# A change to a kernel

A Trainium2 kernel in raw Bass. Each change is traced through the code before it is run; then its result is given, and at the end why.

## The reference

~~~python
import numpy as np
import jax
import jax.numpy as jnp
def _softmax(x, axis=-1):
    return jax.nn.softmax(x, axis=axis)
def _gelu(x):
    return jax.nn.gelu(x, approximate=True)
def _silu(x):
    return jax.nn.silu(x)
def _sigmoid(x):
    return jax.nn.sigmoid(x)
def _layernorm(x, axis=-1, eps=1e-05):
    m = jnp.mean(x, axis=axis, keepdims=True)
    v = jnp.var(x, axis=axis, keepdims=True)
    return (x - m) / jnp.sqrt(v + eps)
def _scatter_add(tgt, idx, src, axis=0):
    return tgt.at[idx].add(src)
def _segment_sum(src, seg, n):
    return jax.ops.segment_sum(src, seg, n)
kernel_name = 'mk_adj_preln_d1_adj_r2_953be4'
def setup_inputs(seed: int=0):
    np.random.seed(seed)
    _w = jnp.asarray
    def _rec_inputs():
        import jax
        import jax.numpy as jnp
        _gk = jax.random.key(seed)
        x = -0.0005207 + 1.001 * jax.random.normal(jax.random.fold_in(_gk, 1), (8192, 128), jnp.float32)
        _a = jax.random.bernoulli(jax.random.fold_in(_gk, 2), 0.00195312, (8192, 8192))
        adj = _a.astype(jnp.int32)
        return (x, adj)
    x, adj = _rec_inputs()
    def _L0_gnn_setup():
        import jax, jax.numpy as jnp
        import numpy as np
        ALPHA = 0.2
        key = jax.random.key(seed)
        k1, k2, k3, k4 = jax.random.split(key, 4)
        N, Fin, Fout = (4096, 128, 128)
        h = jax.random.normal(k1, (N, Fin), dtype=jnp.float32)
        adj = jax.random.randint(k2, (N, N), 0, 2, dtype=jnp.int32)
        wlim = np.sqrt(6.0 / (Fin + Fout)).astype(np.float32)
        W = jax.random.uniform(k3, (Fin, Fout), dtype=jnp.float32, minval=-wlim, maxval=wlim)
        alim = np.sqrt(6.0 / (2 * Fout + 1)).astype(np.float32)
        a = jax.random.uniform(k4, (2 * Fout, 1), dtype=jnp.float32, minval=-alim, maxval=alim)
        return {'h': h, 'adj': adj, 'W': W, 'a': a}
    _L0_gnn_all = _L0_gnn_setup()
    _L0_gnn_in = {k: v for k, v in _L0_gnn_all.items() if k in ('W', 'a')}
    del _L0_gnn_all
    return {'x': x, 'adj': adj, 'L0_gnn_W': _L0_gnn_in['W'], 'L0_gnn_a': _L0_gnn_in['a']}
def reference(x, adj, L0_gnn_W, L0_gnn_a):
    import jax
    import jax.numpy as jnp
    def _L0_gnn_ref(h, adj, W, a):
        import jax, jax.numpy as jnp
        import numpy as np
        ALPHA = 0.2
        Fout = W.shape[1]
        Wh = h @ W
        a1, a2 = (a[:Fout, 0], a[Fout:, 0])
        f1 = Wh @ a1
        f2 = Wh @ a2
        e = jax.nn.leaky_relu(f1[:, None] + f2[None, :], negative_slope=ALPHA)
        e = jnp.where(adj == 0, -jnp.inf, e)
        attention = jax.nn.softmax(e, axis=1)
        h_prime = attention @ Wh
        return h_prime
    h = jnp.maximum(_layernorm(x, axis=-1), 0.0)
    x = x + _L0_gnn_ref(h, adj, L0_gnn_W, L0_gnn_a)
    return x
_drawn_inputs = setup_inputs
def setup_inputs(seed=0):
    import zlib
    import numpy as np
    out = dict(_drawn_inputs(seed))
    spreads = {}
    factors = {}
    for name, (base, spread) in spreads.items():
        noise = np.random.default_rng([zlib.crc32(name.encode()), seed]).standard_normal(out[name].shape)
        drawn = base * np.exp(spread * noise) if base else spread * noise
        out[name] = jnp.asarray(drawn.astype(out[name].dtype))
    for name, factor in factors.items():
        out[name] = (out[name] * factor).astype(out[name].dtype)
    return out
~~~

## The kernel

This version passes the check below. Parts that the changes do not touch are left out, as marked.

~~~python
from contextlib import ExitStack
import concourse.bass as bass
from concourse import mybir
ALU = mybir.AluOpType
ACT = mybir.ActivationFunctionType
AX_X = mybir.AxisListType.X
F32 = mybir.dt.float32
F16 = mybir.dt.float16
BF16 = mybir.dt.bfloat16
F8 = mybir.dt.float8e5
I32 = mybir.dt.int32
P = 128
PACK = 4
BANK = 512
CHUNK = PACK * BANK
SLOPE = 0.2
EPS = 1e-5
LOW = 2048.0
TOP = 16384.0
NEG = 3.0e38
SCORE_SCALE = 256.0
ROUND = 12288.0
HALF = 2.0 ** -11
CLAMP = 4000.0
F2_LIMIT = 15.0
SPREAD_LIMIT = 14.0
WH_LIMITS = (2.0 ** -8, 2.0 ** 6)
def gat_kernel(nc, x, adj, W, a, out):
    N, D = x.shape
    Fo = W.shape[1]
    NB = N // P
    NQ = NB // PACK
    NC = N // CHUNK
    QC = CHUNK // (P * PACK)
    GC = PACK * NC
    TMP = 4
    NX = 4
    E1 = Fo + 1
    WC = Fo + 2
    assert D == P and Fo == P and N % CHUNK == 0 and 2 * WC * 2 == WC * 4
    with ExitStack() as ctx:
        def sb(name, shape, dt):
            return ctx.enter_context(nc.sbuf_tensor(name, shape, dt))
        def ps(name, shape, dt):
            return ctx.enter_context(nc.psum_tensor(name, shape, dt))
        def sem(name):
            return ctx.enter_context(nc.semaphore(name))
        x_sb = sb("x_sb", [P, NB, D], F32)
        wh = sb("wh", [P, NB, WC], F32)
# ... lines 50 to 52 left out
        f2row = sb("f2row", [P, N], F32)
# ... lines 54 to 58 left out
        ident = sb("ident", [P, P], F32)
# ... lines 60 to 62 left out
        mean = sb("mean", [P, NB], F32)
        rstd = sb("rstd", [P, NB], F32)
        small = sb("small", [P, 4, NB], F32)
        low = sb("low", [P, 1], F32)
        norms = sb("norms", [P, 1], F32)
        lim = sb("lim", [P, 3], F32)
        glim = sb("glim", [P, 3], F32)
        gs = sb("gs", [P, 8], F32)
        flag = sb("flag", [P, 1], I32)
        f1q = sb("f1q", [P, NB], F32)
        f1c = sb("f1c", [P, 2], F32)
        us = sb("us", [P, NB], F32)
        vs = sb("vs", [P, NB], F32)
        U = sb("U", [P, NB], F32)
        V = sb("V", [P, NB], F32)
        Ul = sb("Ul", [P, NB], F32)
        Vl = sb("Vl", [P, NB], F32)
        num = sb("num", [P, 2, E1], F32)
        inv = sb("inv", [P, 2], F32)
        tmp = sb("tmp", [P, TMP, PACK, E1], F32)
# ... lines 83 to 86 left out
        acc = ps("acc", [P, 4, BANK], F32)
        stage = ps("stage", [P, 4, BANK], F32)
        s = {n: sem(n) for n in (
            "x_loaded0", "x_loaded1", "x_loaded2", "x_loaded3", "w_loaded", "a_loaded",
            "adj_loaded0", "adj_loaded1", "adj_loaded2", "adj_loaded3",
            "ident_zero", "ident_ready", "chunk_read", "rows_done", "out_stored",
            "dve_step", "act_step", "limits_ready", "limits_reduced", "flag_ready",
            "sqrt_ready", "var_ready", "rstd_ready", "xn_ready", "xn_odd_ready", "xt_ready", "ht_ready", "whp_ready", "wh_ready",
            "rowp_ready", "row_ready", "wtp_ready", "wt_ready", "wap_ready", "wx_ready",
            "factors_ready", "norms_ready", "bound_ready", "row_even", "act_masks", "exps_ready", "exparg_ready", "scaled_ready", "high_ready", "pos_ready", "neg_ready",
            "f1_ready", "transposed", "evacuated", "masks_ready", "masks_used", "sums_ready", "first_term",
            "term_ready", "g_step", "g_shift", "g_probs", "g_tp", "g_t", "g_sums")}
        adj_loaded = [s[f"adj_loaded{c}"] for c in range(NC)]
        x_loaded = [s[f"x_loaded{c}"] for c in range(NX)]
        x_dram = x.rearrange("(q p s) d -> p q (s d)", p=P, s=PACK)
        out_dram = out.rearrange("(q p s) d -> p q (s d)", p=P, s=PACK)
        adj_dram = adj.rearrange("(q p s) (c k) -> q s c p k", p=P, s=PACK, k=CHUNK)
        xq = x_sb[:].rearrange("p (q s) d -> p q (s d)", s=PACK)
        XP = NQ // NX
        htb = ht[:].rearrange("p t c -> p (t c)")[:, 0:N].rearrange("p (t k) -> p t k", k=P)
        xn = wh[:].rearrange("p t c -> p (t c)")[:, 0:N].rearrange("p (t k) -> p t k", k=P)
        squares = f2row[:, 0:P]
        stats = f2row[:, P:P + 6 * NB].rearrange("p (t k) -> p t k", k=6)
        f2q = f2row[:].rearrange("p (q k s) -> p q s k", k=P, s=PACK)
        dropv = drop[:].rearrange("p a b -> p (a b)")
        scorev = score[:].rearrange("p a b -> p (a b)")
# ... lines 113 to 119 left out
        def _(sp):
# ... lines 121 to 129 left out
            def load(q, r, c):
                sp.dma_start(adj_sb[:, c, :], adj_dram[q, r, c]).then_inc(adj_loaded[c], 16)
# ... lines 132 to 137 left out
            with sp.Fori(1, NQ) as q:
                for r in range(PACK):
# ... lines 140 to 142 left out
                    if r == 1:
                        sp.wait_ge(s["rows_done"], q * PACK)
                        sp.dma_start(out_dram[:, q - 1, :], xq[:, q - 1, :]).then_inc(s["out_stored"], 16)
            sp.wait_ge(s["rows_done"], NB)
            sp.dma_start(out_dram[:, NQ - 1, :], xq[:, NQ - 1, :]).then_inc(s["out_stored"], 16)
            sp.wait_ge(s["out_stored"], 16 * NQ)
        @block.gpsimd
        def _(pool):
            nc.gpsimd.memset(ident[:], 0.0).then_inc(s["ident_zero"], 1)
            pool.wait_ge(s["ident_zero"], 1)
            nc.gpsimd.affine_select(out=ident[:], in_=ident[:], compare_op=ALU.not_equal, fill=1.0, base=0,
                                    pattern=[[-1, P]], channel_multiplier=1).then_inc(s["ident_ready"], 1)
            for k in range(NX):
                pool.wait_ge(s["rstd_ready"], k + 1)
                for t in range(k * NB // NX + 1, (k + 1) * NB // NX, 2):
                    ins = nc.gpsimd.tensor_scalar(xn[:, t, :], x_sb[:, t, :], mean[:, t:t + 1],
                                                  rstd[:, t:t + 1], ALU.subtract, ALU.mult)
                    if t % PACK == PACK - 1:
                        ins.then_inc(s["xn_odd_ready"], 1)
            pool.wait_ge(s["limits_ready"], 1)
            pool.wait_ge(s["bound_ready"], 1)
            nc.gpsimd.partition_all_reduce(glim[:], lim[:], P,
                                           bass.bass_isa.ReduceOp.max).then_inc(s["limits_reduced"], 1)
            pool.wait_ge(s["flag_ready"], 1)
            fast = pool.value_load(flag[0:1, 0:1], min_val=0, max_val=1)
            with pool.If(fast):
                pool.wait_ge(s["factors_ready"], 1)
                for k in range(2 * NQ):
                    sl, c = slice(k // 2 * PACK, (k // 2 + 1) * PACK), (vs, us)[k % 2]
                    if k >= TMP:
                        pool.wait_ge((s["neg_ready"], s["pos_ready"])[k % 2], (k - TMP) // 2 + 1)
                    nc.gpsimd.tensor_tensor(tmp[:, k % TMP], wh[:, sl, 0:E1],
                                            c[:, sl].unsqueeze(2).to_broadcast([P, PACK, E1]),
                                            ALU.mult).then_inc(s["scaled_ready"], 1)
            with pool.Else():
                pass
        @block.tensor
        def _(pe):
            pe.wait_ge(s["ident_ready"], 1)
            pe.wait_ge(s["w_loaded"], 16)
            nc.tensor.transpose(acc[:, 0, 0:P], wx[:, 0:Fo], ident[:]).then_inc(s["wtp_ready"], 1)
            pe.wait_ge(s["wt_ready"], 1)
            pe.wait_ge(s["a_loaded"], 16)
            nc.tensor.matmul(acc[:, 1, 0:2], wt[:], a_sb[:], start=True, stop=True).then_inc(s["wap_ready"], 1)
            for q in range(NQ + 1):
                if q < NQ:
                    pe.wait_ge(s["xn_ready"], q + 1)
                    pe.wait_ge(s["xn_odd_ready"], q + 1)
                    if q >= 2:
                        pe.wait_ge(s["ht_ready"], q - 1)
                    for r in range(PACK):
                        mm = nc.tensor.transpose(stage[:, q % 2, r * P:(r + 1) * P], xn[:, q * PACK + r, :],
                                                 ident[:])
                    mm.then_inc(s["xt_ready"], 1)
                if q >= 1:
                    g = q - 1
                    if g == 0:
                        pe.wait_ge(s["wx_ready"], 1)
                    pe.wait_ge(s["ht_ready"], g + 1)
                    if g >= 2:
                        pe.wait_ge(s["wh_ready"], g - 1)
                    for r in range(PACK):
                        o = acc[:, 2 * (g % 2) + r // 2, (r % 2) * 256:(r % 2) * 256 + WC]
                        mm = nc.tensor.matmul(o, htb[:, g * PACK + r, :], wx[:], start=(r % 2 == 0),
                                              stop=(r % 2 == 1), skip_group_check=True)
                    mm.then_inc(s["whp_ready"], 1)
            def rows(done):
                for q in range(NQ):
                    if q >= 4:
                        pe.wait_ge(s["row_ready"], done + q - 3)
                    for r in range(PACK):
                        t = q * PACK + r
                        mm = nc.tensor.transpose(acc[:, q % 4, r * P:(r + 1) * P],
                                                 wh[:, t, Fo + 1:WC].to_broadcast([P, P]), ident[:])
                    mm.then_inc(s["rowp_ready"], 1)
            pe.wait_ge(s["wh_ready"], NQ)
            rows(0)
            pe.wait_ge(s["flag_ready"], 1)
            fast = pe.value_load(flag[0:1, 0:1], min_val=0, max_val=1)
            def transposes(n, b, first=False):
                pe.wait_ge(s["chunk_read"], n + 1)
                if not (first and b < 4):
                    pe.wait_ge(s["evacuated"], n - 3)
                for k in range(QC):
                    mm = nc.tensor.transpose(stage[:, b % 4, k * P:(k + 1) * P],
                                             code[:, b % 4, :].bitcast(F32)[:, k * P:(k + 1) * P], ident[:])
                mm.then_inc(s["transposed"], 1)
            def products(n, b, rb, odd, first=False):
                pe.wait_ge(s["masks_ready"], n + 1)
                if b % 2:
                    pe.wait_ge(s["act_masks"], odd)
                c, parity = b % NC, (b // NC) % 2
                if first and b == 0:
                    pe.wait_ge(s["row_ready"], NQ)
                if c == 0 and not (first and b < 2 * NC):
                    pe.wait_ge(s["rows_done"], rb - 1)
                for k in range(QC):
                    for r in range(PACK):
                        t = (c * QC + k) * PACK + r
                        w = slice((r * QC + k) * P, (r * QC + k + 1) * P)
                        if first and rb == 0 and r == 0:
                            pe.wait_ge(s["neg_ready"], c * QC + k + 1)
                            pe.wait_ge(s["pos_ready"], c * QC + k + 1)
                        st, sp_ = (c == 0 and k == 0 and r == 0), (c == NC - 1 and k == QC - 1 and r == PACK - 1)
                        nc.tensor.matmul(acc[:, 2 * parity, 0:2 * E1], mpos[:, b % 2, w], posv[:, t, :, 0:E1],
                                         start=st, stop=sp_)
                        mm = nc.tensor.matmul(acc[:, 2 * parity + 1, 0:2 * E1], mneg[:, b % 2, w],
                                              negv[:, t, :, 0:E1], start=st, stop=sp_)
                mm.then_inc(s["masks_used"], 1)
            with pe.If(fast):
                transposes(0, 0, first=True)
                for b in range(GC):
                    if b == NC - 1:
                        transposes(NC, NC, first=True)
                    products(b, b, b // NC, b // 2 + 1, first=True)
                    ahead = 1 if b < NC - 1 else 2
                    transposes(b + ahead, b + ahead, first=True)
# ... lines 260 to 262 left out
                        products(q * GC + b, b, q * PACK + b // NC, q * (GC // 2) + b // 2 + 1)
                for b in range(GC):
                    if b < GC - 2:
                        transposes((NQ - 1) * GC + b + 2, b + 2)
                    products((NQ - 1) * GC + b, b, (NQ - 1) * PACK + b // NC, (NQ - 1) * (GC // 2) + b // 2 + 1)
            with pe.Else():
                rows(NQ)
                with pe.Fori(0, NB) as t:
                    pe.wait_ge(s["g_probs"], t + 1)
                    for q in range(NQ):
                        if q >= 4:
                            pe.wait_ge(s["g_t"], t * NQ + q - 3)
                        for r in range(PACK):
                            mm = nc.tensor.transpose(stage[:, q % 4, r * P:(r + 1) * P], expoq[:, q, r, :], ident[:])
                        mm.then_inc(s["g_tp"], 1)
                        pe.wait_ge(s["g_t"], t * NQ + q + 1)
                        for r in range(PACK):
                            mm = nc.tensor.matmul(acc[:, 0, 0:Fo], probtv[:, q % 4, r * P:(r + 1) * P],
                                                  wh[:, q * PACK + r, 0:Fo], start=(q == 0 and r == 0),
                                                  stop=(q == NQ - 1 and r == PACK - 1))
                    mm.then_inc(s["g_sums"], 1)
        @block.scalar
        def _(act):
# ... lines 286 to 291 left out
            def root(k):
                sl = slice(k * NB // NX, (k + 1) * NB // NX)
                act.wait_ge(s["var_ready"], k + 1)
                nc.scalar.activation(small[:, 1, sl], small[:, 0, sl], ACT.Sqrt).then_inc(s["sqrt_ready"], 1)
            root(0)
            for q in range(NQ + 1):
                if q % XP == 0 and q // XP + 1 < NX:
                    root(q // XP + 1)
                if q < NQ:
                    act.wait_ge(s["xt_ready"], q + 1)
                    nc.scalar.activation(htb[:, q * PACK:(q + 1) * PACK, :],
                                         stage[:, q % 2, :].rearrange("p (t k) -> p t k", k=P),
                                         ACT.Relu).then_inc(s["ht_ready"], 1)
                if q >= 1:
                    g = q - 1
                    act.wait_ge(s["whp_ready"], g + 1)
                    o = wh[:, g * PACK:(g + 1) * PACK, :].rearrange("p (b r) c -> p b r c", b=2)
                    i = acc[:, 2 * (g % 2):2 * (g % 2) + 2, :].rearrange("p b (r c) -> p b r c", r=2)[:, :, :, 0:WC]
                    for b in range(2):
                        mm = nc.scalar.activation(o[:, b], i[:, b], ACT.Copy)
                    mm.then_inc(s["wh_ready"], 1)
            def rows(done, **how):
                for q in range(NQ):
                    act.wait_ge(s["rowp_ready"], done + q + 1)
                    nc.scalar.activation(f2q[:, q], acc[:, q % 4, :].rearrange("p (s k) -> p s k", k=P), ACT.Copy,
                                         **how).then_inc(s["row_ready"], 1)
            rows(0, scale=SCORE_SCALE, bias=ROUND)
            act.wait_ge(s["flag_ready"], 1)
            fast = act.value_load(flag[0:1, 0:1], min_val=0, max_val=1)
            with act.If(fast):
                act.wait_ge(s["exparg_ready"], 1)
                for k, o in enumerate((us, vs, U, V)):
                    ins = nc.scalar.activation(o[:], small[:, k, :], ACT.Exp)
                ins.then_inc(s["exps_ready"], 1)
                def high_parts(k):
                    q, parts = k // 2, (negv, posv)[k % 2]
                    act.wait_ge(s["scaled_ready"], k + 1)
                    nc.scalar.activation(parts[:, q * PACK:(q + 1) * PACK, 0, 0:E1], tmp[:, k % TMP],
                                         ACT.Copy, scale=1.0 / LOW).then_inc(s["high_ready"], 1)
                def odd_masks(n, b):
                    return (n - b) // 2 + b // 2 + 1
                turned = act.alloc_register("transposed_count")
                masked = act.alloc_register("masks_ready_count")
                def evacuate(n, b, looped=False):
                    if looped or n >= 3:
                        if b % 2:
                            act.wait_ge(s["act_masks"], odd_masks(n, b) - 1)
                    if looped:
                        act.wait_ge(s["transposed"], turned)
                        act.wait_ge(s["masks_ready"], masked)
                        act.reg_add(turned, turned, 1)
                        act.reg_add(masked, masked, 1)
                    else:
                        act.wait_ge(s["transposed"], n + 1)
                        if n >= 2:
                            act.wait_ge(s["masks_ready"], n - 1)
                    nc.scalar.activation(
                        codet[:, b % 2, :].rearrange("p (s w) -> p s w", s=PACK),
                        stage[:, b % 4, :].bitcast(F8).rearrange("p (w s) -> p s w", s=PACK),
                        ACT.Sign).then_inc(s["evacuated"], 1)
                def act_mask(n, b, first=False):
                    act.wait_ge(s["evacuated"], n + 1)
                    if not (first and b < 2):
                        act.wait_ge(s["masks_used"], n - 1)
                    nc.scalar.activation(mneg[:, b % 2, :], codet[:, b % 2, :], ACT.Relu, scale=-1.0
                                         ).then_inc(s["act_masks"], 1)
                def first_term(rb, parity, t):
                    act.wait_ge(s["masks_used"], (rb + 1) * NC)
                    nc.scalar.activation(num[:, parity, :], acc[:, 2 * parity, 0:E1], ACT.Copy,
                                         scale=U[:, bass.ds(t, 1)]).then_inc(s["first_term"], 1)
                for c in range(NC):
                    for q in range(c * QC, (c + 1) * QC):
                        if q == c * QC + QC // 2:
                            evacuate(c, c)
                        high_parts(2 * q)
                        high_parts(2 * q + 1)
                    if c % 2:
                        act_mask(c, c, first=c < 2)
                for b in range(NC, GC):
                    evacuate(b, b)
                    if b % NC == 1:
# ... lines 373 to 380 left out
                        if b % NC == 1:
                            first_term(q * PACK + b // NC - 1, (b // NC - 1) % 2, q * PACK + b // NC - 1)
                        if b % 2:
                            act_mask(q * GC + b, b)
                first_term(NB - 1, (NB - 1) % 2, NB - 1)
            with act.Else():
                rows(NQ)
                with act.Fori(0, NB) as t:
                    act.wait_ge(s["g_shift"], t + 1)
                    nc.scalar.activation(expo, expo, ACT.Exp, bias=gm[:, 1:2],
                                         accum_out=gm[:, 2:3]).then_inc(s["g_probs"], 1)
                    for q in range(NQ):
                        act.wait_ge(s["g_tp"], t * NQ + q + 1)
                        nc.scalar.activation(probtv[:, q % 4, :], stage[:, q % 4, :], ACT.Copy).then_inc(s["g_t"], 1)
        @block.vector
        def _(dve):
            steps = [0]
            def then(ins):
                steps[0] += 1
                ins.then_inc(s["dve_step"], 1)
                dve.wait_ge(s["dve_step"], steps[0])
            me, mo = stats[:, :, 1], stats[:, :, 4]
            def statistics(h):
                dve.wait_ge(x_loaded[h], 16)
                for t in range(h * NB // NX, (h + 1) * NB // NX):
                    ins = nc.vector.bn_stats(stats[:, t, :], x_sb[:, t, :])
                then(ins)
            def variance(h):
                sl = slice(h * NB // NX, (h + 1) * NB // NX)
                nc.vector.tensor_tensor(small[:, 0, sl], me[:, sl], mo[:, sl], ALU.subtract)
                nc.vector.tensor_tensor(small[:, 2, sl], stats[:, sl, 2], stats[:, sl, 5], ALU.add)
                then(nc.vector.tensor_tensor(mean[:, sl], me[:, sl], mo[:, sl], ALU.add))
                nc.vector.tensor_scalar(mean[:, sl], mean[:, sl], 0.5, None, ALU.mult)
                then(nc.vector.tensor_tensor(small[:, 1, sl], small[:, 0, sl], small[:, 0, sl], ALU.mult))
                then(nc.vector.tensor_scalar(small[:, 3, sl], small[:, 1, sl], 0.25, EPS, ALU.mult, ALU.add))
                nc.vector.scalar_tensor_tensor(out=small[:, 0, sl], in0=small[:, 2, sl], scalar=1.0 / D,
                                               in1=small[:, 3, sl], op0=ALU.mult, op1=ALU.add
                                               ).then_inc(s["var_ready"], 1)
            def normalise(h):
                sl = slice(h * NB // NX, (h + 1) * NB // NX)
                dve.wait_ge(s["sqrt_ready"], h + 1)
                then(nc.vector.reciprocal(rstd[:, sl], small[:, 1, sl]))
                then(nc.vector.tensor_tensor(small[:, 2, sl], rstd[:, sl], rstd[:, sl], ALU.mult))
                then(nc.vector.tensor_tensor(small[:, 3, sl], small[:, 2, sl], small[:, 0, sl], ALU.mult))
                then(nc.vector.tensor_scalar(small[:, 2, sl], small[:, 3, sl], -0.5, 1.5, ALU.mult, ALU.add))
                nc.vector.tensor_tensor(rstd[:, sl], rstd[:, sl], small[:, 2, sl], ALU.mult
                                        ).then_inc(s["rstd_ready"], 1)
                dve.wait_ge(s["rstd_ready"], h + 1)
                for t in range(h * NB // NX, (h + 1) * NB // NX, 2):
                    ins = nc.vector.tensor_scalar(xn[:, t, :], x_sb[:, t, :], mean[:, t:t + 1],
                                                  rstd[:, t:t + 1], ALU.subtract, ALU.mult)
                    if t % PACK == PACK - 2:
                        ins.then_inc(s["xn_ready"], 1)
            statistics(0)
            variance(0)
            statistics(1)
            variance(1)
            dve.wait_ge(s["wap_ready"], 1)
            nc.vector.tensor_copy(wx[:, Fo:WC], acc[:, 1, 0:2]).then_inc(s["wx_ready"], 1)
            for h in range(NX):
                normalise(h)
# ... lines 442 to 444 left out
            f1, f2 = wh[:, :, Fo], wh[:, :, Fo + 1]
            dve.wait_ge(s["wh_ready"], NQ)
            nc.vector.reduce_max(lim[:, 0:1], f2, AX_X)
            then(nc.vector.tensor_reduce(low[:], f2, AX_X, ALU.min))
            nc.vector.tensor_scalar(lim[:, 1:2], low[:], -1.0, None, ALU.mult).then_inc(s["limits_ready"], 1)
            then(nc.vector.tensor_scalar(f1q[:], f1, SCORE_SCALE, None, ALU.mult))
            then(nc.vector.tensor_scalar(f1q[:], f1q[:], CLAMP, -CLAMP, ALU.min, ALU.max))
# ... lines 452 to 457 left out
            then(nc.vector.tensor_scalar(gs[:, 2:3], mW, WH_LIMITS[1], gs[:, 1:2], ALU.is_le, ALU.mult))
            then(nc.vector.tensor_scalar(gs[:, 3:4], mW, WH_LIMITS[0], gs[:, 2:3], ALU.is_ge, ALU.mult))
            nc.vector.tensor_scalar(flag[:], gs[:, 3:4], gs[:, 0:1], None, ALU.mult).then_inc(s["flag_ready"], 1)
            dve.wait_ge(s["flag_ready"], 1)
            fast = dve.value_load(flag[0:1, 0:1], min_val=0, max_val=1)
            with dve.If(fast):
                nc.vector.tensor_scalar(small[:, 0, :], f2, F, None, ALU.subtract)
                then(nc.vector.tensor_scalar(Ul[:], f1, F, None, ALU.add))
                nc.vector.tensor_scalar(small[:, 1, :], small[:, 0, :], SLOPE, None, ALU.mult)
                nc.vector.tensor_scalar(small[:, 2, :], Ul[:], 0.0, 1.0 - SLOPE, ALU.min, ALU.mult)
                nc.vector.tensor_scalar(small[:, 3, :], Ul[:], 0.0, -(1.0 - SLOPE), ALU.max, ALU.mult
                                        ).then_inc(s["exparg_ready"], 1)
                dve.wait_ge(s["exparg_ready"], 1)
                then(nc.vector.memset(wh[:, :, Fo:E1], 1.0))
                then(nc.vector.tensor_scalar(gs[:, 4:5], mW, 1.0, None, ALU.max))
                then(nc.vector.reciprocal(gs[:, 5:6], gs[:, 4:5]))
                then(nc.vector.tensor_scalar(gs[:, 6:7], gs[:, 5:6], TOP * LOW, None, ALU.mult))
                dve.wait_ge(s["exps_ready"], 1)
                nc.vector.tensor_scalar(us[:], us[:], gs[:, 6:7], None, ALU.mult)
                nc.vector.tensor_scalar(vs[:], vs[:], gs[:, 6:7], None, ALU.mult).then_inc(s["factors_ready"], 1)
                nc.vector.tensor_scalar(Ul[:], U[:], 1.0 / LOW, None, ALU.mult)
                nc.vector.tensor_scalar(Vl[:], V[:], 1.0 / LOW, None, ALU.mult)
                def low_parts(q):
                    sl = slice(q * PACK, (q + 1) * PACK)
                    for k, parts, done in ((2 * q, negv, "neg_ready"), (2 * q + 1, posv, "pos_ready")):
                        dve.wait_ge(s["high_ready"], k + 1)
                        nc.vector.scalar_tensor_tensor(out=parts[:, sl, 1, 0:E1], in0=parts[:, sl, 0, 0:E1],
                                                       scalar=-LOW, in1=tmp[:, k % TMP], op0=ALU.mult,
                                                       op1=ALU.add).then_inc(s[done], 1)
                def row_chunk(c):
                    sl = slice(c * CHUNK, (c + 1) * CHUNK)
                    dve.wait_ge(s["row_ready"], (c + 1) * QC)
                    nc.vector.tensor_scalar(f2row[:, sl], f2row[:, sl], ROUND, None, ALU.subtract
                                            ).then_inc(s["row_even"], 1)
                def f1_column(t, rb):
                    nc.vector.tensor_copy(f1c[:, rb % 2:rb % 2 + 1], f1q[:, bass.ds(t, 1)]
                                          ).then_inc(s["f1_ready"], 1)
                turned = dve.alloc_register("transposed_count")
                def codes(n, b, t, first=False, last=False, final=False):
                    c, rb = b % NC, b // NC
                    dve.wait_ge(adj_loaded[c], 16 * (t + 1))
                    if first and b < NC:
                        dve.wait_ge(s["row_even"], c + 1)
                    if c == 0:
                        dve.wait_ge(s["f1_ready"], t + 1)
                    if first or last:
                        if not (first and b < 4):
                            dve.wait_ge(s["transposed"], n - 3)
                    else:
                        dve.wait_ge(s["transposed"], turned)
                        dve.reg_add(turned, turned, 1)
                    nc.vector.scalar_tensor_tensor(out=code[:, b % 4, :], in0=f2row[:, c * CHUNK:(c + 1) * CHUNK],
                                                   scalar=f1c[:, rb % 2:rb % 2 + 1], in1=adj_sb[:, c, :],
                                                   op0=ALU.add, op1=ALU.mult, saturate=False
                                                   ).then_inc(s["chunk_read"], 1)
                    if c == NC - 2 and not final:
                        f1_column(t + 1, rb + 1)
                def masks(n, b, first=False):
                    dve.wait_ge(s["evacuated"], n + 1)
                    if not first:
                        dve.wait_ge(s["masks_used"], n - 1)
                    ins = nc.vector.tensor_scalar(mpos[:, b % 2, :], codet[:, b % 2, :], 0.0, None, ALU.max)
                    if b % 2 == 0:
                        ins = nc.vector.tensor_scalar(mneg[:, b % 2, :], codet[:, b % 2, :], -1.0, 0.0,
                                                      ALU.mult, ALU.max)
                    ins.then_inc(s["masks_ready"], 1)
                def finish(step, rb, parity):
                    r, t = num[:, parity, :], rb
                    if step == 0:
                        dve.wait_ge(s["first_term"], rb + 1)
                        ins = nc.vector.scalar_tensor_tensor(out=r, in0=acc[:, 2 * parity, E1:2 * E1],
                                                             scalar=Ul[:, bass.ds(t, 1)], in1=r,
                                                             op0=ALU.mult, op1=ALU.add)
                    else:
                        dve.wait_ge(s["term_ready"], 4 * rb + step)
                    if step in (1, 2):
                        f, o = ((V, 0), (Vl, E1))[step - 1]
                        ins = nc.vector.scalar_tensor_tensor(out=r, in0=acc[:, 2 * parity + 1, o:o + E1],
                                                             scalar=f[:, bass.ds(t, 1)], in1=r,
                                                             op0=ALU.mult, op1=ALU.add)
                    if step == 3:
                        ins = nc.vector.reciprocal(inv[:, parity:parity + 1], num[:, parity, Fo:E1])
                    if step < 4:
                        ins.then_inc(s["term_ready"], 1)
                    else:
                        xt = x_sb[:, bass.ds(t, 1), :].rearrange("p o d -> p (o d)")
                        nc.vector.scalar_tensor_tensor(out=xt, in0=num[:, parity, 0:Fo],
                                                       scalar=inv[:, parity:parity + 1], in1=xt,
                                                       op0=ALU.mult, op1=ALU.add).then_inc(s["rows_done"], 1)
                def chunk(n, b, base, first=False, ahead=True, last=False, lead=3):
                    rb = b // NC
                    masks(n, b)
                    if b % NC >= 1:
                        finish(2 * (b % NC) - 2, base + rb - 1, (rb - 1) % 2)
                    if ahead:
                        codes(n + lead, b + lead, base + (b + lead) // NC, first, last, last and b + lead >= GC - NC)
                    if 1 <= b % NC <= 2:
                        finish(2 * (b % NC) - 1, base + rb - 1, (rb - 1) % 2)
                f1_column(0, 0)
                for c in range(NC):
                    row_chunk(c)
                    codes(c, c, 0, first=True)
                    for q in range(c * QC, (c + 1) * QC):
                        if q == NQ - QC // 2:
                            codes(NC, NC, 1, first=True)
                        low_parts(q)
                    masks(c, c, first=c < 2)
# ... lines 565 to 572 left out
                        chunk(q * GC + b, b, q * PACK)
                for b in range(GC):
                    chunk((NQ - 1) * GC + b, b, (NQ - 1) * PACK, ahead=b < GC - 3, last=True)
                for st in range(5):
                    finish(st, NB - 1, (NB - 1) % 2)
            with dve.Else():
                dve.wait_ge(s["row_ready"], 2 * NQ)
                GS = 3 * NC + 5
                with dve.Fori(0, NB) as t:
                    f1t = wh[:, bass.ds(t, 1), Fo:E1].rearrange("p o c -> p (o c)")
                    for c in range(NC):
                        sl = slice(c * CHUNK, (c + 1) * CHUNK)
                        dve.wait_ge(adj_loaded[c], 16 * (t + 1))
                        nc.vector.tensor_scalar(dropv, adj_sb[:, c, :], 1.0, NEG, ALU.subtract, ALU.mult
                                                ).then_inc(s["chunk_read"], 1)
                        nc.vector.tensor_scalar(scorev, f2row[:, sl], f1t, None, ALU.add).then_inc(s["g_step"], 1)
                        dve.wait_ge(s["g_step"], t * GS + 3 * c + 1)
                        nc.vector.scalar_tensor_tensor(out=scorev, in0=scorev, scalar=SLOPE, in1=scorev,
# ... lines 591 to 611 left out
_INS = ["x", "adj", "L0_gnn_W", "L0_gnn_a"]
def kernel(**inputs):
# ... lines 614 to 619 left out
    for name in _INS:
        v = _np.ascontiguousarray(inputs[name])
        arrays[f"in_{name}_dram"] = v
        args.append(nc.dram_tensor(f"in_{name}_dram", v.shape, _mybir.dt.from_np(v.dtype), kind="ExternalInput").ap())
    shape = inputs["x"].shape
    args.append(nc.dram_tensor("out_0_dram", shape, _mybir.dt.float32, kind="ExternalOutput").ap())
# ... lines 626 to 629 left out
~~~

## The check

Each version is built for the chip and then run in the instruction-level simulator with its race detector on. The run must end, and the outputs must be finite and agree with the reference within bounds. A version can fail by a data race, a semaphore race, a deadlock, NaN or inf, wrong values, a read of memory that it has not written, or a refusal by the build. The simulator fills memory that was never written with NaN and refuses most reads of bytes that still belong to an earlier tile.

## Change 1, to the kernel above

~~~diff
--- before.py
+++ after.py
@@ -71,8 +71,7 @@
         flag = sb("flag", [P, 1], I32)
         f1q = sb("f1q", [P, NB], F32)
         f1c = sb("f1c", [P, 2], F32)
-        us = sb("us", [P, NB], F32)
-        vs = sb("vs", [P, NB], F32)
+        vu = sb("vu", [P, 2, NB], F32)
         U = sb("U", [P, NB], F32)
         V = sb("V", [P, NB], F32)
         Ul = sb("Ul", [P, NB], F32)
@@ -91,7 +90,7 @@
             "adj_loaded0", "adj_loaded1", "adj_loaded2", "adj_loaded3",
             "ident_zero", "ident_ready", "chunk_read", "rows_done", "out_stored",
             "dve_step", "act_step", "limits_ready", "limits_reduced", "flag_ready",
-            "sqrt_ready", "var_ready", "rstd_ready", "xn_ready", "xn_odd_ready", "xt_ready", "ht_ready", "whp_ready", "wh_ready",
+            "sqrt_ready", "var_ready", "rstd_ready", "xn_ready", "centred", "xn_late_ready", "xt_ready", "ht_ready", "whp_ready", "wh_ready",
             "rowp_ready", "row_ready", "wtp_ready", "wt_ready", "wap_ready", "wx_ready",
             "factors_ready", "norms_ready", "bound_ready", "row_even", "act_masks", "exps_ready", "exparg_ready", "scaled_ready", "high_ready", "pos_ready", "neg_ready",
             "f1_ready", "transposed", "evacuated", "masks_ready", "masks_used", "sums_ready", "first_term",
@@ -103,6 +102,7 @@
         adj_dram = adj.rearrange("(q p s) (c k) -> q s c p k", p=P, s=PACK, k=CHUNK)
         xq = x_sb[:].rearrange("p (q s) d -> p q (s d)", s=PACK)
         XP = NQ // NX
+        XH = NB // NX // 2
         htb = ht[:].rearrange("p t c -> p (t c)")[:, 0:N].rearrange("p (t k) -> p t k", k=P)
         xn = wh[:].rearrange("p t c -> p (t c)")[:, 0:N].rearrange("p (t k) -> p t k", k=P)
         squares = f2row[:, 0:P]
@@ -153,12 +153,15 @@
             nc.gpsimd.affine_select(out=ident[:], in_=ident[:], compare_op=ALU.not_equal, fill=1.0, base=0,
                                     pattern=[[-1, P]], channel_multiplier=1).then_inc(s["ident_ready"], 1)
             for k in range(NX):
+                sl = slice((2 * k + 1) * XH, (2 * k + 2) * XH)
                 pool.wait_ge(s["rstd_ready"], k + 1)
-                for t in range(k * NB // NX + 1, (k + 1) * NB // NX, 2):
-                    ins = nc.gpsimd.tensor_scalar(xn[:, t, :], x_sb[:, t, :], mean[:, t:t + 1],
-                                                  rstd[:, t:t + 1], ALU.subtract, ALU.mult)
-                    if t % PACK == PACK - 1:
-                        ins.then_inc(s["xn_odd_ready"], 1)
+                nc.gpsimd.tensor_tensor(xn[:, sl, :], x_sb[:, sl, :],
+                                        mean[:, sl].unsqueeze(2).to_broadcast([P, XH, D]),
+                                        ALU.subtract).then_inc(s["centred"], 1)
+                pool.wait_ge(s["centred"], k + 1)
+                nc.gpsimd.tensor_tensor(xn[:, sl, :], xn[:, sl, :],
+                                        rstd[:, sl].unsqueeze(2).to_broadcast([P, XH, D]),
+                                        ALU.mult).then_inc(s["xn_late_ready"], 1)
             pool.wait_ge(s["limits_ready"], 1)
             pool.wait_ge(s["bound_ready"], 1)
             nc.gpsimd.partition_all_reduce(glim[:], lim[:], P,
@@ -167,12 +170,12 @@
             fast = pool.value_load(flag[0:1, 0:1], min_val=0, max_val=1)
             with pool.If(fast):
                 pool.wait_ge(s["factors_ready"], 1)
-                for k in range(2 * NQ):
-                    sl, c = slice(k // 2 * PACK, (k // 2 + 1) * PACK), (vs, us)[k % 2]
-                    if k >= TMP:
-                        pool.wait_ge((s["neg_ready"], s["pos_ready"])[k % 2], (k - TMP) // 2 + 1)
-                    nc.gpsimd.tensor_tensor(tmp[:, k % TMP], wh[:, sl, 0:E1],
-                                            c[:, sl].unsqueeze(2).to_broadcast([P, PACK, E1]),
+                for q in range(NQ):
+                    sl, h = slice(q * PACK, (q + 1) * PACK), q * 2 % TMP
+                    if 2 * q >= TMP:
+                        pool.wait_ge(s["pos_ready"], q - TMP // 2 + 1)
+                    nc.gpsimd.tensor_tensor(tmp[:, h:h + 2], wh[:, sl, 0:E1].unsqueeze(1).to_broadcast([P, 2, PACK, E1]),
+                                            vu[:, :, sl].unsqueeze(3).to_broadcast([P, 2, PACK, E1]),
                                             ALU.mult).then_inc(s["scaled_ready"], 1)
             with pool.Else():
                 pass
@@ -186,8 +189,10 @@
             nc.tensor.matmul(acc[:, 1, 0:2], wt[:], a_sb[:], start=True, stop=True).then_inc(s["wap_ready"], 1)
             for q in range(NQ + 1):
                 if q < NQ:
-                    pe.wait_ge(s["xn_ready"], q + 1)
-                    pe.wait_ge(s["xn_odd_ready"], q + 1)
+                    if q % XP < XP // 2:
+                        pe.wait_ge(s["xn_ready"], q // XP * (XP // 2) + q % XP + 1)
+                    else:
+                        pe.wait_ge(s["xn_late_ready"], q // XP + 1)
                     if q >= 2:
                         pe.wait_ge(s["ht_ready"], q - 1)
                     for r in range(PACK):
@@ -206,17 +211,16 @@
                         mm = nc.tensor.matmul(o, htb[:, g * PACK + r, :], wx[:], start=(r % 2 == 0),
                                               stop=(r % 2 == 1), skip_group_check=True)
                     mm.then_inc(s["whp_ready"], 1)
-            def rows(done):
-                for q in range(NQ):
-                    if q >= 4:
-                        pe.wait_ge(s["row_ready"], done + q - 3)
-                    for r in range(PACK):
-                        t = q * PACK + r
-                        mm = nc.tensor.transpose(acc[:, q % 4, r * P:(r + 1) * P],
-                                                 wh[:, t, Fo + 1:WC].to_broadcast([P, P]), ident[:])
-                    mm.then_inc(s["rowp_ready"], 1)
+            def row(q, n):
+                if n >= 4:
+                    pe.wait_ge(s["row_ready"], n - 3)
+                for r in range(PACK):
+                    mm = nc.tensor.transpose(acc[:, n % 4, r * P:(r + 1) * P],
+                                             wh[:, q * PACK + r, Fo + 1:WC].to_broadcast([P, P]), ident[:])
+                mm.then_inc(s["rowp_ready"], 1)
             pe.wait_ge(s["wh_ready"], NQ)
-            rows(0)
+            for q in range(NQ // 2):
+                row(q, q)
             pe.wait_ge(s["flag_ready"], 1)
             fast = pe.value_load(flag[0:1, 0:1], min_val=0, max_val=1)
             def transposes(n, b, first=False):
@@ -250,7 +254,10 @@
                                               negv[:, t, :, 0:E1], start=st, stop=sp_)
                 mm.then_inc(s["masks_used"], 1)
             with pe.If(fast):
-                transposes(0, 0, first=True)
+                for q in range(NQ // 2, NQ):
+                    if q == NQ - QC:
+                        transposes(0, 0, first=True)
+                    row(q, q)
                 for b in range(GC):
                     if b == NC - 1:
                         transposes(NC, NC, first=True)
@@ -266,7 +273,8 @@
                         transposes((NQ - 1) * GC + b + 2, b + 2)
                     products((NQ - 1) * GC + b, b, (NQ - 1) * PACK + b // NC, (NQ - 1) * (GC // 2) + b // 2 + 1)
             with pe.Else():
-                rows(NQ)
+                for q in range(NQ):
+                    row(q, NQ // 2 + q)
                 with pe.Fori(0, NB) as t:
                     pe.wait_ge(s["g_probs"], t + 1)
                     for q in range(NQ):
@@ -310,22 +318,22 @@
                     for b in range(2):
                         mm = nc.scalar.activation(o[:, b], i[:, b], ACT.Copy)
                     mm.then_inc(s["wh_ready"], 1)
-            def rows(done, **how):
-                for q in range(NQ):
-                    act.wait_ge(s["rowp_ready"], done + q + 1)
-                    nc.scalar.activation(f2q[:, q], acc[:, q % 4, :].rearrange("p (s k) -> p s k", k=P), ACT.Copy,
-                                         **how).then_inc(s["row_ready"], 1)
-            rows(0, scale=SCORE_SCALE, bias=ROUND)
+            def row(q, n, **how):
+                act.wait_ge(s["rowp_ready"], n + 1)
+                nc.scalar.activation(f2q[:, q], acc[:, n % 4, :].rearrange("p (s k) -> p s k", k=P), ACT.Copy,
+                                     **how).then_inc(s["row_ready"], 1)
+            for q in range(NQ // 2):
+                row(q, q, scale=SCORE_SCALE, bias=ROUND)
             act.wait_ge(s["flag_ready"], 1)
             fast = act.value_load(flag[0:1, 0:1], min_val=0, max_val=1)
             with act.If(fast):
                 act.wait_ge(s["exparg_ready"], 1)
-                for k, o in enumerate((us, vs, U, V)):
-                    ins = nc.scalar.activation(o[:], small[:, k, :], ACT.Exp)
+                for k, o in enumerate((vu[:, 1], vu[:, 0], U[:], V[:])):
+                    ins = nc.scalar.activation(o, small[:, k, :], ACT.Exp)
                 ins.then_inc(s["exps_ready"], 1)
                 def high_parts(k):
                     q, parts = k // 2, (negv, posv)[k % 2]
-                    act.wait_ge(s["scaled_ready"], k + 1)
+                    act.wait_ge(s["scaled_ready"], k // 2 + 1)
                     nc.scalar.activation(parts[:, q * PACK:(q + 1) * PACK, 0, 0:E1], tmp[:, k % TMP],
                                          ACT.Copy, scale=1.0 / LOW).then_inc(s["high_ready"], 1)
                 def odd_masks(n, b):
@@ -363,6 +371,9 @@
                     for q in range(c * QC, (c + 1) * QC):
                         if q == c * QC + QC // 2:
                             evacuate(c, c)
+                        if q < NQ // 4:
+                            for k in (NQ // 2 + 2 * q, NQ // 2 + 2 * q + 1):
+                                row(k, k, scale=SCORE_SCALE, bias=ROUND)
                         high_parts(2 * q)
                         high_parts(2 * q + 1)
                     if c % 2:
@@ -384,7 +395,8 @@
                             act_mask(q * GC + b, b)
                 first_term(NB - 1, (NB - 1) % 2, NB - 1)
             with act.Else():
-                rows(NQ)
+                for q in range(NQ):
+                    row(q, NQ // 2 + q)
                 with act.Fori(0, NB) as t:
                     act.wait_ge(s["g_shift"], t + 1)
                     nc.scalar.activation(expo, expo, ACT.Exp, bias=gm[:, 1:2],
@@ -426,10 +438,10 @@
                 nc.vector.tensor_tensor(rstd[:, sl], rstd[:, sl], small[:, 2, sl], ALU.mult
                                         ).then_inc(s["rstd_ready"], 1)
                 dve.wait_ge(s["rstd_ready"], h + 1)
-                for t in range(h * NB // NX, (h + 1) * NB // NX, 2):
+                for t in range(2 * h * XH, (2 * h + 1) * XH):
                     ins = nc.vector.tensor_scalar(xn[:, t, :], x_sb[:, t, :], mean[:, t:t + 1],
                                                   rstd[:, t:t + 1], ALU.subtract, ALU.mult)
-                    if t % PACK == PACK - 2:
+                    if t % PACK == PACK - 1:
                         ins.then_inc(s["xn_ready"], 1)
             statistics(0)
             variance(0)
@@ -461,6 +473,14 @@
             dve.wait_ge(s["flag_ready"], 1)
             fast = dve.value_load(flag[0:1, 0:1], min_val=0, max_val=1)
             with dve.If(fast):
+                def row_chunk(c):
+                    sl = slice(c * CHUNK, (c + 1) * CHUNK)
+                    dve.wait_ge(s["row_ready"], (c + 1) * QC)
+                    nc.vector.tensor_scalar(f2row[:, sl], f2row[:, sl], ROUND, None, ALU.subtract
+                                            ).then_inc(s["row_even"], 1)
+                def f1_column(t, rb):
+                    nc.vector.tensor_copy(f1c[:, rb % 2:rb % 2 + 1], f1q[:, bass.ds(t, 1)]
+                                          ).then_inc(s["f1_ready"], 1)
                 nc.vector.tensor_scalar(small[:, 0, :], f2, F, None, ALU.subtract)
                 then(nc.vector.tensor_scalar(Ul[:], f1, F, None, ALU.add))
                 nc.vector.tensor_scalar(small[:, 1, :], small[:, 0, :], SLOPE, None, ALU.mult)
@@ -472,9 +492,10 @@
                 then(nc.vector.tensor_scalar(gs[:, 4:5], mW, 1.0, None, ALU.max))
                 then(nc.vector.reciprocal(gs[:, 5:6], gs[:, 4:5]))
                 then(nc.vector.tensor_scalar(gs[:, 6:7], gs[:, 5:6], TOP * LOW, None, ALU.mult))
+                row_chunk(0)
+                f1_column(0, 0)
                 dve.wait_ge(s["exps_ready"], 1)
-                nc.vector.tensor_scalar(us[:], us[:], gs[:, 6:7], None, ALU.mult)
-                nc.vector.tensor_scalar(vs[:], vs[:], gs[:, 6:7], None, ALU.mult).then_inc(s["factors_ready"], 1)
+                nc.vector.tensor_scalar(vu[:], vu[:], gs[:, 6:7], None, ALU.mult).then_inc(s["factors_ready"], 1)
                 nc.vector.tensor_scalar(Ul[:], U[:], 1.0 / LOW, None, ALU.mult)
                 nc.vector.tensor_scalar(Vl[:], V[:], 1.0 / LOW, None, ALU.mult)
                 def low_parts(q):
@@ -484,14 +505,6 @@
                         nc.vector.scalar_tensor_tensor(out=parts[:, sl, 1, 0:E1], in0=parts[:, sl, 0, 0:E1],
                                                        scalar=-LOW, in1=tmp[:, k % TMP], op0=ALU.mult,
                                                        op1=ALU.add).then_inc(s[done], 1)
-                def row_chunk(c):
-                    sl = slice(c * CHUNK, (c + 1) * CHUNK)
-                    dve.wait_ge(s["row_ready"], (c + 1) * QC)
-                    nc.vector.tensor_scalar(f2row[:, sl], f2row[:, sl], ROUND, None, ALU.subtract
-                                            ).then_inc(s["row_even"], 1)
-                def f1_column(t, rb):
-                    nc.vector.tensor_copy(f1c[:, rb % 2:rb % 2 + 1], f1q[:, bass.ds(t, 1)]
-                                          ).then_inc(s["f1_ready"], 1)
                 turned = dve.alloc_register("transposed_count")
                 def codes(n, b, t, first=False, last=False, final=False):
                     c, rb = b % NC, b // NC
@@ -553,9 +566,9 @@
                         codes(n + lead, b + lead, base + (b + lead) // NC, first, last, last and b + lead >= GC - NC)
                     if 1 <= b % NC <= 2:
                         finish(2 * (b % NC) - 1, base + rb - 1, (rb - 1) % 2)
-                f1_column(0, 0)
                 for c in range(NC):
-                    row_chunk(c)
+                    if c >= 1:
+                        row_chunk(c)
                     codes(c, c, 0, first=True)
                     for q in range(c * QC, (c + 1) * QC):
                         if q == NQ - QC // 2:
@@ -576,7 +589,7 @@
                 for st in range(5):
                     finish(st, NB - 1, (NB - 1) % 2)
             with dve.Else():
-                dve.wait_ge(s["row_ready"], 2 * NQ)
+                dve.wait_ge(s["row_ready"], NQ // 2 + NQ)
                 GS = 3 * NC + 5
                 with dve.Fori(0, NB) as t:
                     f1t = wh[:, bass.ds(t, 1), Fo:E1].rearrange("p o c -> p (o c)")
~~~

### Trace

1. The hunks in order; N=8192, NB=64, NQ=16, NC=4, QC=4, GC=16, TMP=4, NX=4, E1=129, WC=130.
 - `us`, `vs` become `vu[P,2,NB]`.
 - Semaphore `xn_odd_ready` gives way to `centred` and `xn_late_ready`.
 - `XH = NB // NX // 2` = 8 is added.
 - Pool normalises 8 tiles per part in two tensor_tensor calls on `xn`.
 - Pool scaling becomes 16 double-width products into `tmp[:, h:h+2]`.
 - PE waits by half-part on `xn_ready` or `xn_late_ready`.
 - PE `rows` becomes `row(q, n)`: 8 rows before the flag, 8 inside the If around `transposes(0,0)`, 16 in the Else (acc banks n%4).
 - Act mirrors this, writes exps into `vu`, and waits `scaled_ready` at k//2+1.
 - DVE normalises contiguous tiles, moves `row_chunk(0)` and `f1_column(0,0)` up, and scales `vu` once.
 - The Else wait becomes `NQ // 2 + NQ`.

2. Space and names. `vu` has the bytes of `us` plus `vs`. The semaphore list grows by one and stays below the 256 on the core, of which some are reserved. All printed uses of `us`, `vs` and `xn_odd_ready` are replaced. `row_chunk` and `f1_column` are defined at the top of the If, before their first call.

3. Normalisation split. Part h owns tiles 16h..16h+15. DVE takes `range(2 * h * XH, (2 * h + 1) * XH)`: tiles 0..7 for h=0, 48..55 for h=3, which are quads 4h and 4h+1. Pool takes 8..15 and 56..63, quads 4h+2 and 4h+3. Every tile is covered once.
 `xn_ready` rises at t%4==3, twice per part. PE waits for `q // XP * (XP // 2) + q % XP + 1`: q=0→1, q=1→2, q=4→3, q=13→8. For q=2,3 it waits `xn_late_ready`≥1 and for q=14,15 ≥4. Each value names the part that wrote the quad.

4. Is the second Pool pass ordered behind the first? The first increments `centred`, and `pool.wait_ge(s["centred"], k + 1)` precedes the second. The Trainium skill's GPSIMD page warns that consecutive Pool instructions are no barrier between Q7 cores; here there is a semaphore, and each core reads only its own partitions. The operands `mean` and `rstd` come from DVE behind `rstd_ready`, and `mean` was already waited on with `then`. `x_sb` is ordered through the DVE statistics.

5. `xn` lies over `wh`. Could Act's `wh` write hit a quad not yet written or transposed? Group g of `wh` covers flat columns 520g..520g+519; quad q of `xn` covers 512q..512q+511. Group 0 touches quads 0,1; group 1 (520..1039) touches 1,2; group 7 (3640..4159) touches 7,8; group 15 touches only 15. So the need is quads g and g+1.
 Act waits `whp_ready` g+1, raised by matmuls that PE issues after transposing quad g+1; the TensorE page has matmuls starting and completing in program order. That transpose waited for the final Pool or DVE write. The batched Pool write for part h touches only quads 4h+2 and 4h+3, whose `wh` cover comes from groups 4h+1 to 4h+3. Group 4h+1 also waits for quad 4h+2's transpose, so it follows the whole Pool batch. Ordered.

6. Does the first phase still progress? Act's `root(0)` and `root(1)` need `var_ready` 1 and 2, which DVE gives before `normalise`. Quads 0,1 need DVE part 0 and quads 2,3 need Pool part 0, both behind `rstd_ready`≥1. `root(2)` comes at q=4, after quads 0..3. The lines that give later variances are left out (442 to 444 may hold them); the new waits ask only for part h to serve part h. No new cycle.

7. Operands of the new Pool product. Output is [P,2,4,129] in `tmp`. in0 has free steps (0,130,1) with counts (2,4,129); in1 has (64,1,0). That is three free dims each. The DVE state page gives the tensor_tensor layout as three 3-D patterns, and the SBUF page keeps partitions in a separate count, so three free dims fit. All operands are in SBUF.
 Does the order match the consumers? k=2q uses negv with the old `vs`; `vu[:, 0]` receives the k=1 exp, the old `vs`, and lands in tmp slot h=2q%4. k=2q+1 takes slot h+1 from `vu[:, 1]`, the old `us`. The values are the same.

8. Reuse of `tmp`. q=2 writes slots 0,1 again after `pos_ready`≥1; q=3 waits 2; q=15 waits 14. DVE's `low_parts(0)` runs neg then pos, each behind `high_ready`, so pos 1 implies both Act reads and both DVE reads of those slots; DVE is strict FIFO. Act waits `scaled_ready` k//2+1: k=0,1→1, k=31→16, and 16 increments exist.

9. `vu` writers: the first two of four activations, the last of the four raising `exps_ready`; DVE waits it, then scales all of `vu` by `gs[:, 6:7]`, which `then` has waited for. Pool waits `factors_ready`. No reader comes earlier.

10. PE and Act rows. PE does n=0..7, row n≥4 waiting `row_ready` n-3, so bank n%4 has been read. Act evacuates 0..7 before its flag wait. Fast path: PE does 8..11 (waits 5..8, already met), then `transposes(0,0)` needing `chunk_read`≥1, then rows 12..15 needing 9..12.
 Act: q=0 rows 8,9, then high 0,1; q=1 rows 10,11, then high 2,3; q=2 `evacuate(0,0)`, rows 12,13; q=3 rows 14,15. Evacuate waits `transposed`≥1, which PE issues before row 12. The orders agree.

11. Can `chunk_read` 1 arrive while Act is held? DVE does `row_chunk(0)` (`row_ready`≥4, met before the flag), `f1_column`, then `exps_ready`. Act gives exps first thing in the If and needs only `exparg_ready`, issued earlier by DVE. DVE then runs `codes(0,0,0)` before any `low_parts`, so `chunk_read` 1 waits on no high part. Low parts 0..3 need Act's high 0..7; high 4,5 need scaled 3, which needs `pos_ready` 1 from high 0,1. `row_chunk(1)` needs 8, `row_chunk(2)` 12, `row_chunk(3)` 16; all sixteen rows fall in Act's c=0 pass. No cycle.

12. acc reuse. `products(0,...)` writes banks 0 and 1 only after `pe.wait_ge(s["row_ready"], NQ)`, so Act has read rows 12..15. Stage bank 0 for `transposes(0,0)` follows the `ht_ready` waits for all groups. No shared bank is open on two engines.

13. Rows 8..15 now read `wh[:, t, Fo+1]` after the flag, while DVE runs `memset(wh[:, :, Fo:E1], 1.0)`. Is that column 129? Fo:E1 is 128:129, one column, so the f2 column 129 is untouched. Pool's scaling only reads 0..128. No overlap in bytes.

14. `f2row`: early `row_chunk(0)` changes columns 0..2047 while Act writes rows 8..15, columns 4096..8191. Disjoint; chunk c waits for exactly its own four rows. `f1_column` reads `f1q`, whose writes in the printed lines are under `then`; `codes` still waits `f1_ready`≥1 and `row_even`≥1.

15. Else: PE and Act use n=8..23, waits n-3 and n+1, same bank n%4 on both sides; 24 increments match the DVE wait for 24, and all 16 quads are rewritten unscaled. Sound.

16. Weighing. Semaphore counts, orders and values all agree in the printed lines. The riskiest access is the late PE read of `wh` column 129 beside the memset and the moved row evacuations; against the memset it closes on `Fo:E1` being one column, and the acc banks of the evacuations close on the `row_ready` wait for NQ in `products`. The remaining doubt is the three-free-dim broadcast operand and aliases declared in omitted lines. The forecast is a pass.

Verdict before the run: it passes the check (chance of passing: 87 in 100).

### Result

The version passed the check.

## Why change 1 passed

A near version deadlocked:

~~~text
DeadlockException: Deadlock detected!
simulate(): machine quiescent with 60 timeline(s) still parked — deadlock:
  core 0 I-286: parked on SemWait { wait: SyncWait { sync_type: semaphore, id: 145, ant_name: Some("pos_ready"), wait_mode: sem_ge_imm, wait_value: Some(3), wait_reg: None }, receive_overhead_ns: 35 }
  core 0 I-3028: parked on SemWait { wait: SyncWait { sync_type: semaphore, id: 148, ant_name: Some("transposed"), wait_mode: sem_ge_imm, wait_value: Some(1), wait_reg: None }, receive_overhead_ns: 8 }
[cut]
~~~

From that version to this one:

~~~diff
--- before.py
+++ after.py
@@ -256,6 +256,7 @@
             with pe.If(fast):
                 for q in range(NQ // 2, NQ):
+                    if q == NQ - QC:
+                        transposes(0, 0, first=True)
                     row(q, q)
-                transposes(0, 0, first=True)
                 for b in range(GC):
                     if b == NC - 1:
@@ -371,6 +372,7 @@
                         if q == c * QC + QC // 2:
                             evacuate(c, c)
-                        if q < NQ // 2:
-                            row(NQ // 2 + q, NQ // 2 + q, scale=SCORE_SCALE, bias=ROUND)
+                        if q < NQ // 4:
+                            for k in (NQ // 2 + 2 * q, NQ // 2 + 2 * q + 1):
+                                row(k, k, scale=SCORE_SCALE, bias=ROUND)
                         high_parts(2 * q)
                         high_parts(2 * q + 1)
~~~

The easiest break is the handshake between the deferred rows and the first mask transposes. PE's `row(q, n)` waits for `row_ready` n-3, while Act's `evacuate(0, 0)`, at q=2, waits for `transposed` 1.

In the near version PE issued rows 8 to 15 before `transposes(0, 0, first=True)`, and Act evacuated one row per q. Act had done rows 0 to 9, `row_ready` 10, when it reached evacuate. PE's row 14 needs 11, so each waited on the other.

The message fits: I-3028 on `transposed` 1 is likely Act's evacuate. I-286 on `pos_ready` 3 is likely Pool at q=4, a follower, since Act had finished high parts for q=0 and 1 only.

Here `if q == NQ - QC:` puts the transposes after row 11, whose wait of 8 is met before the flag. Act also does rows 8 to 11 before evacuate, giving 12, all that row 15 needs. By count either edit alone opens this cycle, but the first alone leaves another: Act, with `row_ready` at 14, would wait in `evacuate(1, 1)` for `transposed` 2, while PE's first `products`, which comes before those transposes, waits for `row_ready` 16. Neither edit was run alone. The rule comes from the code: two in-order engines must not each wait for a step behind the other's wait.

The trace in hindsight. The forecast was right. Step 10 decided it: it put `transposes(0,0)` before row 12 and found Act's rows in a matching order; step 11 covered DVE.

One slip, in step 11: "all sixteen rows fall in Act's c=0 pass". Rows 0 to 7 are evacuated before the flag; only 8 to 15 fall in that pass. The conclusion stands.

Step 6 leaned on lines left out for the later variances. Step 7 applied a Vector engine layout to a Pool instruction; the pass settles that the builder and simulator accept that operand, and nothing about the chip.

To carry over. When work is deferred into a phase where two engines feed each other, list both engines' instruction orders and check, at each blocking wait, how many increments the other can have made by then.
